# Two-layer attention stack with quantised attention and gated feed-forward

A Trainium2 kernel in raw Bass, and a series of changes to it. Each change is traced through the code, then its result is given.

The kernel loops over four batches, and in each batch over two chunks of 512 tokens, first for layer 0 and layer 1's query, key and value projections, then for the rest of layer 1 and the feed-forward. SP loads weight blocks into w_raw; Pool, ACT and DVE split them into w_hi and w_lo, and PE multiplies with three products per pair of halves. PSUM is used as eight banks whose order of fills is tabulated in FILL; PE raises `filled` for a bank and the engine that drains it raises `emptied`. Attention units run as a software pipeline over steps `s`, in which PE, DVE, ACT and Pool work on different units and meet at semaphores. Counts are cumulative over batches: `Signal.at` adds `b * per_batch` to the count within a batch.

## The inputs

The reference program's inputs, by name, type and shape:

~~~text
x: float32 [4, 1024, 512]
ctx_1024: float32 [4, 64, 512]
fside_Bx16xSxS2_0: float32 [4, 16, 1024, 64]
L0_xattn_wq: float32 [512, 1024]
L0_xattn_bq: float32 [1024]
L0_xattn_wk: float32 [512, 1024]
L0_xattn_bk: float32 [1024]
L0_xattn_wv: float32 [512, 1024]
L0_xattn_bv: float32 [1024]
L0_xattn_wo: float32 [1024, 512]
L0_xattn_bo: float32 [512]
L0_xattn_ln_g: float32 [512]
L0_xattn_ln_b: float32 [512]
L1_xattn_ln1_g: float32 [512]
L1_xattn_ln1_b: float32 [512]
L1_xattn_ln2_g: float32 [512]
L1_xattn_ln2_b: float32 [512]
L1_xattn_ln3_g: float32 [512]
L1_xattn_ln3_b: float32 [512]
L1_xattn_a1_wq: float32 [512, 512]
L1_xattn_a1_wk: float32 [512, 512]
L1_xattn_a1_wv: float32 [512, 512]
L1_xattn_a1_wo: float32 [512, 512]
L1_xattn_a1_bo: float32 [512]
L1_xattn_a2_wq: float32 [512, 512]
L1_xattn_a2_wk: float32 [512, 512]
L1_xattn_a2_wv: float32 [512, 512]
L1_xattn_a2_wo: float32 [512, 512]
L1_xattn_a2_bo: float32 [512]
L1_xattn_ff_w1: float32 [512, 4096]
L1_xattn_ff_b1: float32 [4096]
L1_xattn_ff_w2: float32 [2048, 512]
L1_xattn_ff_b2: float32 [512]
L1_xattn_d_q1: float32 [1]
L1_xattn_d_k1: float32 [1]
L1_xattn_d_v1: float32 [1]
L1_xattn_d_w1: float32 [1]
L1_xattn_d_q2: float32 [1]
L1_xattn_d_k2: float32 [1]
L1_xattn_d_v2: float32 [1]
L1_xattn_d_w2: float32 [1]
~~~

## The kernel

This version passes the check below. Parts that the changes do not touch are left out, as marked.

~~~python
from contextlib import ExitStack
import concourse.bass as bass
from concourse import mybir
F32 = mybir.dt.float32
F32R = mybir.dt.float32r
BF16 = mybir.dt.bfloat16
FP16 = mybir.dt.float16
ALU = mybir.AluOpType
ACT = mybir.ActivationFunctionType
AX = mybir.AxisListType.X
P = 128
B, S, D = 4, 1024, 512
SC = 64
H = 16
DK0, DH = 64, 32
CH = 512
NC = S // CH
NT = CH // P
KT = D // P
PAIRS = H // 2
HG = H // 4
FF = 2048
FT = FF // P
KEYT = S // P
UNITS = HG * NT * 4
ROUND = 12582912.0
HALF = 1024.0
EPS0, EPS1 = 1e-6, 1e-5
Q_LOW, Q_HIGH = -128.0, 127.0
W_HIGH = 255.0
RAW, SPLIT = 2, 2
def weight_blocks():
    def whole(name, row, col):
        return (name, row, col, col + 256)
    blocks = [whole("k0", 0, 0), whole("k0", 0, 512), whole("v0", 0, 0), whole("v0", 0, 512),
              whole("k2", 0, 0), whole("v2", 0, 0)]
    for _ in range(NC):
        blocks += [whole("q0", 0, 0), whole("q0", 0, 512), whole("o0", 0, 0), whole("o0", 512, 0),
                   whole("q1", 0, 0), whole("k1", 0, 0), whole("v1", 0, 0)]
    for _ in range(NC):
        blocks += [whole("o1", 0, 0), whole("q2", 0, 0), whole("o2", 0, 0)]
        up = [("f1", 0, 256 * i, FF + 256 * i) for i in range(FF // 256)]
        down = [whole("f2", 512 * j, 0) for j in range(FF // 512)]
        blocks += up[0:4] + down[0:1] + up[4:6] + down[1:2] + up[6:8] + down[2:4]
    return blocks
BLOCKS = weight_blocks()
NBLK = len(BLOCKS)
A_BLK = 7
C_BLK = (NBLK - 6 - NC * A_BLK) // NC
FIRST_A = [6 + A_BLK * c for c in range(NC)]
LO_BY_DVE = (1, 2, 3, 4, 5, 6)
HI_BY_ACT = LO_BY_DVE + tuple(n + 4 for n in FIRST_A)
HI_NORM_DVE = (0, 1)
DOWN = (7, 10, 13, 14)
FIRST_C = [6 + NC * A_BLK + C_BLK * c for c in range(NC)]
def before(blocks, n):
    return n - sum(1 for i in blocks if i < n)
def bank_fills():
    fills = [("ctxT", 0), ("k0", 0, 1), ("k0", 1, 2), ("v0", 0, 3), ("k0T", 7), ("v0", 1, 4), ("k2", 5), ("v2", 6), ("k2T", 0)]
    for c in range(NC):
        fills += [("xT", c, k, k) for k in range(KT)]
        for m in range(PAIRS):
            fills += [("q0", c, m, m % 2), ("s0", c, m, 2 + m % 2), ("p0T", c, m, 4 + m % 2), ("c0", c, m, 6 + m % 2)]
        fills += [("o0", c, t, t) for t in range(NT)]
        fills += [("h1T", c, k, 4 + k) for k in range(KT)]
        fills += [("q1", c, m, m) for m in range(KT)]
        fills += [("k1", c, m, 4 + m) for m in range(KT)]
        fills += [("v1", c, t, t) for t in range(NT)]
    for c in range(NC):
        fills += [("s1", c, u, 2 * (u % 3)) for u in range(UNITS)]
        fills += [("p1T", c, u, 4 if u >= UNITS - 7 and u % 2 else 6) for u in range(UNITS)]
        fills += [("a1", c, g, 7) for g in range(HG)]
        fills += [("o1", c, t, t) for t in range(NT)]
        fills += [("h2T", c, k, 4 + k) for k in range(KT)]
        fills += [("q2", c, m, m) for m in range(KT)]
        for t in range(NT):
            fills += [("s2", c, t, 4 + 2 * (t % 2)), ("p2T", c, t, t % 2), ("a2", c, t, 2 + t % 2)]
        fills += [("o2", c, t, t) for t in range(NT)]
        fills += [("h3T", c, k, 4 + k) for k in range(KT)]
        for i in range(FT):
            fills += [("g", c, i, 4 + 2 * (i % 2)), ("a", c, i, 5 + 2 * (i % 2))]
        fills += [("f2", c, t, t) for t in range(NT)]
    place, count = {}, [0] * 8
    for *key, bank in fills:
        place[tuple(key)] = (bank, count[bank])
        count[bank] += 1
    return place, count
FILL, FILLS = bank_fills()
def tmp_order():
    order = []
    for c in range(NC):
        order += [("q0", c, m) for m in range(PAIRS)] + [("h1T", c, k) for k in range(KT)]
    for c in range(NC):
        for kind in ("a1", "h2T", "a2", "h3T"):
            order += [(kind, c, k) for k in range(4)]
    return {key: n for n, key in enumerate(order)}
TMP = tmp_order()
def norm_order():
    order = []
    for c in range(NC):
        for t in range(NT):
            order += [(2 * c, t), (2 * c + 1, t)]
    order += [(j, t) for j in range(2 * NC, 4 * NC) for t in range(NT)]
    return {key: n for n, key in enumerate(order)}
NORM = norm_order()
def block_ends():
# ... lines 107 to 111 left out
    for c in range(NC):
# ... lines 113 to 116 left out
        ends += up[0:4] + down[0:1] + up[4:6] + down[1:2] + up[6:8] + down[2:4]
    return ends, partial
BLOCK_END, PARTIALS = block_ends()
ORDER = {key: n for n, key in enumerate(FILL)}
EARLY = 2
N_CONST = 7 + 9 + 8
class Signal:
    def __init__(self, sem, per_batch, credit=0):
        self.sem, self.per_batch, self.credit = sem, per_batch, credit
    def at(self, b, k):
        assert k + self.credit >= 1
        return b * self.per_batch + (k + self.credit)
def build(nc, a, out):
    ctx = ExitStack()
    with ctx:
        def sb(name, shape, dt=F32):
            return ctx.enter_context(nc.sbuf_tensor(name, shape, dt))
        def sem(name):
            return ctx.enter_context(nc.semaphore(name))
        def signal(name, per_batch, credit=0):
            return Signal(sem(name), per_batch, credit)
        w_raw = [sb(f"w_raw{i}", [P, 4, 512]) for i in range(RAW)]
        w_hi = [sb(f"w_hi{i}", [P, 4, 512], F32R) for i in range(SPLIT)]
        w_lo = [sb(f"w_lo{i}", [P, 4, 512], F32R) for i in range(SPLIT)]
        x = sb("x", [P, NC * NT, D])
        q1 = sb("q1", [P, HG, S], BF16)
        k1 = sb("k1", [P, HG, S], BF16)
        v1 = sb("v1", [P, KEYT, D], BF16)
        ht_hi = sb("ht_hi", [P, KT, CH], F32R)
        ht_lo = sb("ht_lo", [P, KT, CH], F32R)
        tmp = [sb(f"tmp{i}", [P, CH]) for i in range(2)]
        k0_hi = sb("k0_hi", [P, PAIRS, P], F32R)
        k0_lo = sb("k0_lo", [P, PAIRS, P], F32R)
        v0_hi = sb("v0_hi", [P, PAIRS, P], F32R)
        v0_lo = sb("v0_lo", [P, PAIRS, P], F32R)
        k2 = sb("k2", [P, HG, 4 * SC], BF16)
        v2 = sb("v2", [P, PAIRS, 2 * DH], BF16)
        rows = {n: sb(f"row_{n}", [P, a[n].shape[0]]) for n in
                ("L0_xattn_bv", "L0_xattn_bo", "L0_xattn_ln_g", "L0_xattn_ln_b", "L1_xattn_a1_bo",
                 "L1_xattn_a2_bo", "L1_xattn_ff_b2")}
        cols = {n: sb(f"col_{n}", [P, a[n].shape[0] // P]) for n in
                ("L0_xattn_bq", "L0_xattn_bk", "L1_xattn_ln1_g", "L1_xattn_ln1_b", "L1_xattn_ln2_g",
                 "L1_xattn_ln2_b", "L1_xattn_ln3_g", "L1_xattn_ln3_b", "L1_xattn_ff_b1")}
        deltas = ("L1_xattn_d_q1", "L1_xattn_d_k1", "L1_xattn_d_v1", "L1_xattn_d_w1",
                  "L1_xattn_d_q2", "L1_xattn_d_k2", "L1_xattn_d_v2", "L1_xattn_d_w2")
        delta = sb("delta", [P, 8])
        inv = sb("inv", [P, 8])
        scale = sb("scale", [P, 2])
        nscale = sb("nscale", [P, 2])
        unit_v = sb("unit_v", [P, 2])
        bq8 = sb("bq8", [P, PAIRS])
        ident = sb("ident", [P, P])
        ident16 = sb("ident16", [P, P], FP16)
        stats = sb("stats", [P, NT, 6])
        mv = sb("mv", [P, NT, 2])
        ve = sb("ve", [P, NT])
        rstd = sb("rstd", [P, NT])
        mhalf = sb("mhalf", [P, NT])
        mx = [sb(f"row_max{i}", [P, H]) for i in range(2)]
        rs = [sb(f"row_sum{i}", [P, H]) for i in range(NT)]
        rr = [sb(f"row_scale{i}", [P, H]) for i in range(NT)]
        mx1 = sb("mx1", [P, 4])
        nb1 = sb("nb1", [P, 4])
        sum1 = sb("sum1", [P, 8])
        den1 = sb("den1", [P, 8])
        rec1 = sb("rec1", [P, 8])
        def scope(items):
            with ExitStack() as s:
                return [s.enter_context(nc.sbuf_tensor(n, sh, dt)) for n, sh, dt in items]
        _, z = scope([("pad_c0", [P, 2 * PAIRS, CH], F32), ("z", [P, NT, D], F32)])
        c0_hi, c0_lo, q0h0, q0h1, q0l0, q0l1, p0h0, p0h1, p0l0, p0l1, e00, e01, e02, e03, f0, f1 = scope(
            [("c0_hi", [P, PAIRS, CH], F32R), ("c0_lo", [P, PAIRS, CH], F32R)]
            + [(f"q0_{n}", [P, CH], F32R) for n in ("hi0", "hi1", "lo0", "lo1")]
            + [(f"p0_{n}", [P, CH], F32R) for n in ("hi0", "hi1", "lo0", "lo1")]
            + [(f"e0_{i}", [P, NT, 2, SC], F32) for i in range(4)]
            + [(f"fbias{i}", [P, NT, 2, SC], F32) for i in range(2)])
        q0_hi, q0_lo, p0_hi, p0_lo = [q0h0, q0h1], [q0l0, q0l1], [p0h0, p0h1], [p0l0, p0l1]
        e0, fbias = [e00, e01, e02, e03], [f0, f1]
        NE, NH = 8, 4
        bufs = scope([(f"e1_{i}", [P, S], F32) for i in range(NE)] + [(f"w1_{i}", [P, S], FP16) for i in range(NH)]
                     + [(f"w1T_{i}", [P, KEYT, P], BF16) for i in range(8)])
        e1, w1, w1T = bufs[:NE], bufs[NE:NE + NH], bufs[NE + NH:]
        bufs = scope([("q2T", [P, HG, CH], BF16)] + [(f"e2_{i}", [P, H, SC], F32) for i in range(NT)]
                     + [(f"w2_{i}", [P, H * SC], FP16) for i in range(2)] + [(f"w2T_{i}", [P, PAIRS, P], BF16) for i in range(2)])
        q2T, e2, w2, w2T = bufs[0], bufs[1:NT + 1], bufs[NT + 1:NT + 3], bufs[NT + 3:]
        bufs = scope([(f"u_hi{i}", [P, 4, CH], F32R) for i in range(2)] + [(f"u_lo{i}", [P, 4, CH], F32R) for i in range(2)]
                     + [(f"gate{i}", [P, CH], F32) for i in range(2)] + [(f"prod{i}", [P, CH], F32) for i in range(2)])
        u_hi, u_lo, gate, prod = bufs[0:2], bufs[2:4], bufs[4:6], bufs[6:8]
        (ctx_sb, kv_tmp0, kv_tmp1, kv_tmp2, *k_rows) = scope(
            [("ctx_sb", [SC, D], F32)] + [(f"kv_tmp{i}", [P, CH], F32) for i in range(3)] + [(f"k_rows{i}", [SC, D], F32) for i in range(3)])
        (_, _, qt0, qt1) = scope([("pad_z", [P, NT, D], F32), ("pad_q2", [P, 12 * 1024 // 4], F32),
                                  ("qt0", [P, CH], F32), ("qt1", [P, CH], F32)])
        kv_tmp, qt = [kv_tmp0, kv_tmp1, kv_tmp2], [qt0, qt1]
        psum = ctx.enter_context(nc.psum_tensor("psum", [P, 8, 512], F32))
        waits_over = sem("waits_over")
        consts_loaded, consts_ready, ident_ready = sem("consts_loaded"), sem("consts_ready"), sem("ident_ready")
        raw_loaded = [signal(f"raw_loaded{i}", 32 * NBLK // RAW) for i in range(RAW)]
        w_split = signal("w_split", NBLK - len(LO_BY_DVE), 2)
        w_split_dve = signal("w_split_dve", len(LO_BY_DVE))
        w_hi_act = signal("w_hi_act", len(HI_BY_ACT))
        partial = signal("partial", PARTIALS, 1)
        w_hi_done = signal("w_hi_done", NBLK - len(HI_BY_ACT))
        ctx_loaded = signal("ctx_loaded", 16)
        x_loaded = [signal(f"x_loaded{c}", 16) for c in range(NC)]
# ... lines 221 to 235 left out
        rstd_ready = signal("rstd_ready", NC * 4 * NT)
        z_ready = signal("z_ready", NC * 3 * NT)
        qkv1_ready = signal("qkv1_ready", NC * 12)
        maxed1 = signal("maxed1", NC * UNITS)
        nb_ready = signal("nb_ready", NC * UNITS)
        rec_ready = signal("rec_ready", NC * UNITS // 4)
        w1_ready = signal("w1_ready", NC * UNITS)
# ... lines 243 to 250 left out
        def bank(i):
            return psum[:, i, :]
        def wait_filled(eng, b, key):
            i, n = FILL[key]
            eng.wait_ge(filled[i].sem, filled[i].at(b, n + 1))
        def wait_emptied(eng, b, key):
            i, n = FILL[key]
            eng.wait_ge(emptied[i].sem, emptied[i].at(b, n + 1))
        def wait_block_split(eng, b, n):
            if n in LO_BY_DVE:
                eng.wait_ge(w_split_dve.sem, w_split_dve.at(b, LO_BY_DVE.index(n) + 1))
            else:
                eng.wait_ge(w_split.sem, w_split.at(b, before(LO_BY_DVE, n + 1)))
        def wait_block_used(eng, b, n):
            kind, *rest = BLOCK_END[n]
            back = 0 if n >= 0 else 1
            if kind == "partial":
                eng.wait_ge(partial.sem, partial.at(b, rest[0] + 1 - back * PARTIALS))
            else:
                i, m = FILL[BLOCK_END[n]]
                eng.wait_ge(filled[i].sem, filled[i].at(b, m + 1 - back * FILLS[i]))
        def wait_split(eng, b, key):
            eng.wait_ge(tmp_used.sem, tmp_used.at(b, TMP[key] + 1))
        def halves(row, c1, c2, w):
            src = a[w][row:row + 512]
            return [src[:, c1:c1 + 256].rearrange("(k p) n -> p k n", p=P),
                    src[:, c2:c2 + 256].rearrange("(k p) n -> p k n", p=P)]
        W_NAMES = {"q0": "L0_xattn_wq", "k0": "L0_xattn_wk", "v0": "L0_xattn_wv", "o0": "L0_xattn_wo",
# ... lines 279 to 283 left out
        def _(sp):
            with sp.Fori(0, B) as b:
                def load_block(n):
                    wait_block_split(sp, b, n - RAW)
                    name, row, c1, c2 = BLOCKS[n]
                    for i, src in enumerate(halves(row, c1, c2, W_NAMES[name])):
                        sp.dma_start(w_raw[n % RAW][:, :, 256 * i:256 * i + 256], src).then_inc(raw_loaded[n % RAW].sem, 16)
                def load_bias(c, m):
                    n = c * PAIRS + m
                    if n >= 2:
                        wait_emptied(sp, b, ("s0", (n - 2) // PAIRS, (n - 2) % PAIRS))
                    for h in range(2):
                        src = a["fside"][bass.ds(b, 1), 2 * m + h, c * CH:(c + 1) * CH, :]
                        sp.dma_start(fbias[n % 2][:, :, h, :], src.rearrange("o (t p) s -> p (o t) s", p=P)
                                     ).then_inc(f_loaded[n % 2].sem, 16)
                def load_x(c):
                    sp.wait_ge(out_stored[c].sem, out_stored[c].at(b, 0))
                    sp.dma_start(x[:, c * NT:(c + 1) * NT, :],
                                 a["x"][bass.ds(b, 1), c * CH:(c + 1) * CH, :].rearrange("o (t p) d -> p (o t) d", p=P)
                                 ).then_inc(x_loaded[c].sem, 16)
# ... lines 304 to 331 left out
        def _(pool):
# ... lines 333 to 338 left out
            with pool.Fori(0, B) as b:
                def split_hi(n):
                    pool.wait_ge(raw_loaded[n % RAW].sem, raw_loaded[n % RAW].at(b, 32 * (n // RAW + 1)))
                    wait_block_used(pool, b, n - SPLIT)
                    pool.sem_inc(waits_over, 1)
                    pool.tensor_scalar(w_hi[n % SPLIT][:], w_raw[n % RAW][:], 1.0, 0.0, ALU.mult, ALU.add
                                       ).then_inc(w_hi_done.sem, 1)
                def split_lo(n, k=slice(0, 4)):
                    if n in HI_BY_ACT:
                        pool.wait_ge(w_hi_act.sem, w_hi_act.at(b, HI_BY_ACT.index(n) + 1))
                        pool.sem_inc(waits_over, 1)
                    else:
                        pool.wait_ge(w_hi_done.sem, w_hi_done.at(b, before(HI_BY_ACT, n + 1)))
                    ins = pool.tensor_tensor(w_lo[n % SPLIT][:, k], w_raw[n % RAW][:, k], w_hi[n % SPLIT][:, k].bitcast(F32),
                                             ALU.subtract)
                    if k.stop == 4:
                        ins.then_inc(w_split.sem, 1)
                def split(n):
                    split_hi(n)
                    split_lo(n)
                def rsqrt(j, t):
                    pool.wait_ge(var_ready.sem, var_ready.at(b, NORM[j, t] + 1))
                    pool.tensor_tensor(rstd[:, t:t + 1], ve[:, t:t + 1], mhalf[:, t:t + 1], ALU.pow).then_inc(rstd_ready.sem, 1)
                def add_bias(c, bias):
                    xc = x[:, c * NT:(c + 1) * NT, :]
                    row = rows[bias][:].rearrange("p (o d) -> p o d", o=1).broadcast_to((P, NT, D))
                    pool.tensor_tensor(xc, xc, row, ALU.add).then_inc(bias_added.sem, 1)
                def wait_normalised(n):
                    pool.wait_ge(z_ready.sem, z_ready.at(b, n * NT))
                def scale_unit(c, u):
                    n = c * UNITS + u
                    pool.wait_ge(rec_ready.sem, rec_ready.at(b, n // 4 + 1))
                    if u >= NH:
                        wait_filled(pool, b, ("p1T", c, u - NH))
                    pool.sem_inc(waits_over, 1)
                    pool.tensor_scalar(w1[u % NH][:], e1[u % NE][:], rec1[:, u % 8:u % 8 + 1], HALF,
                                       ALU.mult, ALU.add).then_inc(w1_ready.sem, 1)
# ... lines 376 to 439 left out
        def _(act):
# ... lines 441 to 454 left out
            with act.Fori(0, B) as b:
                def to_tmp(key, hi, view=lambda v: v, **kw):
                    n = TMP[key]
                    wait_filled(act, b, key)
                    act.wait_ge(tmp_used.sem, tmp_used.at(b, n + 1 - 2))
                    i = FILL[key][0]
                    if hi is not None:
                        act.activation(hi, view(bank(i)), ACT.Identity, **kw)
                    act.activation(tmp[n % 2][:], bank(i), ACT.Identity, **kw).then_inc(emptied[i].sem, 1)
                def norm_T(kind, c, g, bb):
                    for k in range(KT):
                        key = (kind, c, k)
                        to_tmp(key, None if k in HI_NORM_DVE else ht_hi[:, k, :], scale=cols[g][:, k:k + 1], bias=cols[bb][:, k:k + 1])
                def block_hi(n):
                    act.wait_ge(raw_loaded[n % RAW].sem, raw_loaded[n % RAW].at(b, 32 * (n // RAW + 1)))
                    wait_block_used(act, b, n - SPLIT)
                    act.activation(w_hi[n % SPLIT][:], w_raw[n % RAW][:], ACT.Copy).then_inc(w_hi_act.sem, 1)
                def to_rows(key, dst):
                    wait_filled(act, b, key)
                    i = FILL[key][0]
                    act.activation(dst, bank(i)[0:SC, :], ACT.Copy).then_inc(emptied[i].sem, 1)
# ... lines 476 to 550 left out
        def _(dve):
            steps = [0]
            def link(ins):
                steps[0] += 1
                ins.then_inc(step, 1)
                return ins
            def landed():
                dve.wait_ge(step, steps[0])
            def restart():
                landed()
                dve.sem_clear(step)
                steps[0] = 0
# ... lines 563 to 575 left out
            dve.tensor_copy(ident16[:], ident[:])
            dve.tensor_scalar(nscale[:], scale[:], -1.0, None, ALU.mult).then_inc(consts_ready, 1)
            for s in [tmp_used] + emptied:
                dve.sem_inc(s.sem, s.credit)
            restart()
            with dve.Fori(0, B) as b:
                count = {"qt": 0}
                def emptied_bank(ins, key):
                    return ins.then_inc(emptied[FILL[key][0]].sem, 1)
                def lo_part(lo, v, hi):
                    return dve.tensor_tensor(lo, v, hi.bitcast(F32), ALU.subtract)
                def take_rest(key, hi, lo, view=lambda v: v):
                    wait_emptied(dve, b, key)
                    lo_part(lo, view(tmp[TMP[key] % 2][:]), hi).then_inc(tmp_used.sem, 1)
                def block_lo(n):
                    dve.wait_ge(w_hi_act.sem, w_hi_act.at(b, HI_BY_ACT.index(n) + 1))
                    lo_part(w_lo[n % SPLIT][:], w_raw[n % RAW][:], w_hi[n % SPLIT][:]).then_inc(w_split_dve.sem, 1)
                def quantise(key, width, inv_delta, write):
                    i = FILL[key][0]
                    wait_filled(dve, b, key)
                    t = qt[count["qt"] % 2][:, 0:width]
                    count["qt"] += 1
                    emptied_bank(dve.tensor_scalar(t, bank(i)[:, 0:width], inv_delta, ROUND, ALU.mult, ALU.add), key)
                    wait_emptied(dve, b, key)
                    link(dve.tensor_scalar(t, t, ROUND + Q_LOW, ROUND + Q_HIGH, ALU.max, ALU.min))
                    landed()
                    return write(t)
                def unround(dst, v):
                    return dve.tensor_scalar(dst, v, -ROUND, None, ALU.add)
# ... lines 605 to 640 left out
                def write_k2(t):
                    t = t.rearrange("p (m s) -> p m s", s=SC)
                    for h in range(4):
                        p = slice(32 * h, 32 * h + 32)
                        ins = unround(k2[p, :, SC * h:SC * h + SC], t[p])
                    return ins
                def write_v2(t):
                    t = t.rearrange("p (m h d) -> p m h d", h=2, d=DH)
                    for i, (p, _) in enumerate(parts):
                        ins = unround(v2[p, :, DH * i:DH * i + DH], t[p, :, i, :])
                    return ins
                quantise(("v2",), D, inv[:, 6:7], write_v2).then_inc(kv_ready.sem, 1)
                quantise(("k2T",), HG * SC, inv[:, 5:6], write_k2).then_inc(kv_ready.sem, 1)
                def residual(kind, c, t):
                    key = (kind, c, t)
                    xt = x[:, c * NT + t, :]
                    wait_filled(dve, b, key)
                    return dve.tensor_tensor(xt, bank(FILL[key][0]), xt, ALU.add)
                def variance(c, t, eps):
                    link(dve.bn_stats(stats[:, t, :], x[:, c * NT + t, :]))
                    landed()
                    link(dve.bn_aggr(mv[:, t, :], stats[:, t, :]))
                    landed()
                    dve.tensor_scalar(ve[:, t:t + 1], mv[:, t, 1:2], eps, None, ALU.add).then_inc(var_ready.sem, 1)
                def wait_rstd(j, t):
                    dve.wait_ge(rstd_ready.sem, rstd_ready.at(b, NORM[j, t] + 1))
                def wait_bias(j):
                    dve.wait_ge(bias_added.sem, bias_added.at(b, j + 1))
                def residual_variance(kind, c, t, eps):
                    emptied_bank(residual(kind, c, t), (kind, c, t))
                    wait_emptied(dve, b, (kind, c, t))
                    variance(c, t, eps)
                def normalise(c, j, t):
                    wait_rstd(j, t)
                    dve.tensor_scalar(z[:, t, :], x[:, c * NT + t, :], mv[:, t, 0:1], rstd[:, t:t + 1],
                                      ALU.subtract, ALU.mult).then_inc(z_ready.sem, 1)
                def residual_norm(kind, c, j, steps=range(NT + 1)):
                    for s in steps:
                        if s < NT:
                            residual_variance(kind, c, s, EPS1)
                        if s >= 1:
                            normalise(c, j, s - 1)
                def split_norm_T(kind, c):
                    for k in range(KT):
                        if k in HI_NORM_DVE:
                            wait_emptied(dve, b, (kind, c, k))
                            link(dve.tensor_copy(ht_hi[:, k, :], tmp[TMP[kind, c, k] % 2][:]))
                            landed()
                        take_rest((kind, c, k), ht_hi[:, k, :], ht_lo[:, k, :])
# ... lines 690 to 753 left out
                for c in range(NC):
                    for s in range(UNITS + 15):
                        u = s - 9
                        if 0 <= u < UNITS:
                            wait_filled(dve, b, ("p1T", c, u))
                            if u % 4 == 0 and u >= 8:
                                hg, t = divmod(u // 4 - 2, 4)
                                if t == 3:
                                    wait_filled(dve, b, ("a1", c, hg))
                                else:
                                    dve.wait_ge(w1T_used.sem, w1T_used.at(b, (c * HG + hg) * 3 + t + 1))
                            emptied_bank(dve.tensor_scalar(w1T[u % 8][:].rearrange("p k q -> p (k q)"),
                                                           bank(FILL["p1T", c, u][0]).bitcast(FP16), -HALF, W_HIGH, ALU.add, ALU.min),
                                         ("p1T", c, u))
                        u = s - 1
                        if 0 <= u < UNITS:
                            wait_filled(dve, b, ("s1", c, u))
                            i = FILL["s1", c, u][0]
                            dve.tensor_reduce(mx1[:, u % 4:u % 4 + 1], psum[:, i:i + 2, :].rearrange("p i n -> p (i n)"),
                                              AX, ALU.max).then_inc(maxed1.sem, 1)
                        g = (s - 6) // 4
                        if s >= 6 and (s - 6) % 4 == 0 and g < UNITS // 4:
# ... lines 776 to 822 left out
                    for i in range(FT):
# ... lines 824 to 830 left out
                        if i % 4 == 0 and j >= 2:
                            wait_block_used(dve, b, FIRST_C[c] + DOWN[j - 2])
                        hi, lo = u_hi[j % 2][:, i % 4, :], u_lo[j % 2][:, i % 4, :]
                        link(dve.tensor_copy(hi, prod[i % 2][:]))
# ... lines 835 to 841 left out
        def _(pe):
# ... lines 843 to 846 left out
            with pe.Fori(0, B) as b:
                def wait_empty(key):
                    i, n = FILL[key]
                    pe.wait_ge(emptied[i].sem, emptied[i].at(b, n))
                def wait_bank(i, key):
                    n = sum(1 for k in FILL if FILL[k][0] == i and ORDER[k] < ORDER[key])
                    pe.wait_ge(emptied[i].sem, emptied[i].at(b, n))
                def done(ins, key):
                    return ins.then_inc(filled[FILL[key][0]].sem, 1)
                def wait_block(n):
                    wait_block_split(pe, b, n)
                def part(ins):
                    return ins.then_inc(partial.sem, 1)
                def three(o, s_hi, s_lo, m_hi, m_lo, first, last):
                    pe.matmul(o, s_hi, m_hi, start=first, stop=False)
                    pe.matmul(o, s_hi, m_lo, start=False, stop=False)
                    return pe.matmul(o, s_lo, m_hi, start=False, stop=last)
                def w_cols(n, k, cs):
                    return w_hi[n % SPLIT][:, k, cs], w_lo[n % SPLIT][:, k, cs]
                def feature_major(o, n, cs, width=CH, wait=lambda k: None):
                    for k in range(KT):
                        wait(k)
                        ins = three(o, *w_cols(n, k, cs), ht_hi[:, k, 0:width], ht_lo[:, k, 0:width], k == 0, k == KT - 1)
                    return ins
                def token_major(o, n, t, hi, lo, k0=0, first=True, last=True, wait=lambda k: None, ks=range(4)):
                    q = slice(t * P, t * P + P)
                    for k in ks:
                        wait(k)
                        ins = three(o, hi[:, k0 + k, q], lo[:, k0 + k, q], *w_cols(n, k, slice(0, 512)),
                                    first and k == 0, last and k == 3)
                    return ins
                count = {"z": 0}
                def transposes(kind, c, t, row):
                    for k in range(KT):
                        key = (kind, c, k)
                        if t == 0:
                            wait_empty(key)
                        ins = pe.transpose(bank(FILL[key][0])[:, t * P:t * P + P], row[:, k * P:k * P + P], ident[:])
                        if t == NT - 1:
                            done(ins, key)
                def norm_T(kind, c, t):
                    count["z"] += 1
                    pe.wait_ge(z_ready.sem, z_ready.at(b, count["z"]))
                    transposes(kind, c, t, z[:, t, :])
                def when_split(kind, c, first):
                    return (lambda k: wait_split(pe, b, (kind, c, k))) if first else (lambda k: None)
                pe.wait_ge(ctx_loaded.sem, ctx_loaded.at(b, 16))
                wait_empty(("ctxT",))
                pe.sem_inc(waits_over, 1)
                for k in range(KT):
                    ins = pe.transpose(bank(0)[:, k * SC:k * SC + SC], ctx_sb[:, k * P:k * P + P], ident[0:SC, 0:SC])
                done(ins, ("ctxT",))
                wait_emptied(pe, b, ("ctxT",))
                def context_product(n, key):
                    wait_block(n)
                    wait_empty(key)
                    done(token_major(bank(FILL[key][0]), n, 0, ht_hi, ht_lo), key)
                def transpose_keys(key, rows_of, n_tiles):
                    wait_empty(key)
                    pe.sem_inc(waits_over, 1)
                    for m in range(n_tiles):
                        ins = pe.transpose(bank(FILL[key][0])[:, m * SC:m * SC + SC], rows_of(m), ident[0:SC, 0:SC])
                    done(ins, key)
                context_product(0, ("k0", 0))
                context_product(1, ("k0", 1))
# ... lines 912 to 919 left out
                for c in range(NC):
                    n0 = FIRST_A[c]
                    pe.wait_ge(x_loaded[c].sem, x_loaded[c].at(b, 16))
                    for t in range(NT):
# ... lines 924 to 926 left out
                    for s in range(PAIRS + 5):
                        if s < PAIRS:
# ... lines 929 to 931 left out
                            wait_empty(key)
                            split = (lambda k: wait_emptied(pe, b, ("xT", c, k))) if s == 0 else (lambda k: None)
                            done(feature_major(bank(s % 2), n0 + s // 4, slice(s % 4 * P, s % 4 * P + P), wait=split), key)
                        m = s - 1
                        if 0 <= m < PAIRS:
# ... lines 937 to 939 left out
                            for t in range(NT):
                                q = slice(t * P, t * P + P)
                                ins = three(bank(2 + m % 2)[:, q], q0_hi[m % 2][:, q], q0_lo[m % 2][:, q],
                                            k0_hi[:, m, :], k0_lo[:, m, :], True, True)
                            done(ins, key)
                        m = s - 4
                        if 0 <= m < PAIRS:
# ... lines 947 to 968 left out
                    for s in range(NT + 2):
                        if s < NT:
# ... lines 971 to 973 left out
                            for half in range(s < EARLY, 2):
                                split = (lambda k: wait_emptied(pe, b, ("c0", c, 4 * half + k))) if s == 0 else (lambda k: None)
                                if s == 0:
                                    wait_block(n0 + 2 + half)
                                ins = token_major(bank(s), n0 + 2 + half, s, c0_hi, c0_lo, 4 * half, half == 0, half == 1, split)
                            done(ins, key)
                        if s >= 2:
                            norm_T("h1T", c, s - 2)
                    for i, kind in enumerate(("q1", "k1")):
                        wait_block(n0 + 4 + i)
                        for m in range(HG):
                            key = (kind, c, m)
                            wait_empty(key)
                            done(feature_major(bank(FILL[key][0]), n0 + 4 + i, slice(m * P, m * P + P),
                                               wait=when_split("h1T", c, i == 0 and m == 0)), key)
                    wait_block(n0 + 6)
                    for t in range(NT):
                        key = ("v1", c, t)
                        wait_empty(key)
                        done(token_major(bank(t), n0 + 6, t, ht_hi, ht_lo), key)
                for c in range(NC):
                    pe.wait_ge(qkv1_ready.sem, qkv1_ready.at(b, NC * 12))
                    for i in (1, 3, 5):
                        wait_bank(i, ("s1", c, 0))
                    for s in range(UNITS + 13):
                        if s < UNITS:
                            hg, t, h = s // 16, s // 4 % 4, s % 4
                            p = slice(DH * h, DH * h + DH)
                            q = c * CH + t * P
                            wait_empty(("s1", c, s))
                            for i in range(2):
                                ins = pe.matmul(bank(FILL["s1", c, s][0] + i), q1[p, hg, q:q + P], k1[p, hg, 512 * i:512 * i + 512],
                                                start=True, stop=True)
                            done(ins, ("s1", c, s))
                        u = s - 8
                        if 0 <= u < UNITS:
                            pe.wait_ge(w1_ready.sem, w1_ready.at(b, c * UNITS + u + 1))
                            wait_empty(("p1T", c, u))
                            for k in range(KEYT):
                                ins = pe.transpose(bank(FILL["p1T", c, u][0]).bitcast(FP16)[:, k * P:k * P + P],
                                                   w1[u % NH][:, k * P:k * P + P], ident16[:])
                            done(ins, ("p1T", c, u))
                        g, part4 = divmod(s - 13, 4)
                        if s >= 13 and g < UNITS // 4:
                            hg, t = g // 4, g % 4
                            if part4 == 0:
                                wait_emptied(pe, b, ("p1T", c, 4 * g + 3))
                                if t == 0:
                                    wait_empty(("a1", c, hg))
                            for k in (2 * part4, 2 * part4 + 1):
                                for h in range(4):
                                    hd = DH * (4 * hg + h)
                                    ins = pe.matmul(bank(FILL["a1", c, hg][0])[DH * h:DH * h + DH, t * P:t * P + P], v1[:, k, hd:hd + DH],
                                                    w1T[4 * (g % 2) + h][:, k, :], start=(k == 0), stop=(k == KEYT - 1))
                            if part4 == 3:
                                if t == 3:
                                    done(ins, ("a1", c, hg))
                                else:
                                    ins.then_inc(w1T_used.sem, 1)
                        if s >= UNITS + 4 and (s - UNITS) % 3 == 1 and (s - UNITS - 4) // 3 < EARLY:
                            t = (s - UNITS - 4) // 3
                            if t == 0:
                                wait_emptied(pe, b, ("s1", c, UNITS - 1))
                                wait_block(FIRST_C[c])
                                wait_split(pe, b, ("a1", c, KT - 2))
                            wait_empty(("o1", c, t))
                            token_major(bank(t), FIRST_C[c], t, ht_hi, ht_lo, 0, True, False, ks=range(KT - 1))
                    n0 = FIRST_C[c]
                    for t in range(NT + 2):
                        if t < NT:
                            key = ("o1", c, t)
                            if t == 0:
                                wait_split(pe, b, ("a1", c, HG - 1))
                            if t >= EARLY:
                                wait_empty(key)
                            done(token_major(bank(t), n0, t, ht_hi, ht_lo, first=t >= EARLY,
                                             ks=(KT - 1,) if t < EARLY else range(KT)), key)
                        if t >= 2:
                            norm_T("h2T", c, t - 2)
                    wait_block(n0 + 1)
                    for m in range(HG):
                        key = ("q2", c, m)
                        wait_empty(key)
                        done(feature_major(bank(m), n0 + 1, slice(m * P, m * P + P), wait=when_split("h2T", c, m == 0)), key)
                    pe.wait_ge(q2_ready.sem, q2_ready.at(b, c * HG + HG))
                    for i in (5, 7):
                        wait_bank(i, ("s2", c, 0))
                    for s in range(NT + 4):
                        if s < NT:
                            key = ("s2", c, s)
                            wait_empty(key)
                            for m in range(HG):
                                o = psum[:, FILL[key][0] + m // 2, 256 * (m % 2):256 * (m % 2) + 256]
                                ins = pe.matmul(o, q2T[:, m, s * P:s * P + P], k2[:, m, :], start=True, stop=True)
                            done(ins, key)
                        t = s - 2
                        if 0 <= t < NT:
# ... lines 1071 to 1073 left out
                            for k in range(PAIRS):
                                ins = pe.transpose(bank(t % 2).bitcast(FP16)[:, k * P:k * P + P], w2[t % 2][:, k * P:k * P + P], ident16[:])
                            done(ins, key)
                        t = s - 3
                        if 0 <= t < NT:
# ... lines 1079 to 1081 left out
                            for m in range(PAIRS):
                                p = 64 * (m % 2)
                                ins = pe.matmul(bank(2 + t % 2)[p:p + 64, m // 2 * P:m // 2 * P + P], v2[:, m, :], w2T[t % 2][:, m, :],
                                                start=True, stop=True)
                            done(ins, key)
                        t = s - 4
                        if t >= 0:
# ... lines 1089 to 1096 left out
                    def up(n, i8):
                        wait_block(n)
                        for i2 in range(2):
                            i = 2 * i8 + i2
                            for kind, at in (("g", 256), ("a", 0)):
                                key = (kind, c, i)
                                wait_empty(key)
                                done(feature_major(bank(FILL[key][0]), n, slice(at + i2 * P, at + i2 * P + P),
                                               wait=when_split("h3T", c, i == 0 and kind == "g")), key)
                    def down(n, j):
                        wait_block(n)
                        pe.wait_ge(u_ready.sem, u_ready.at(b, c * FT + 4 * j + 4))
                        for t in range(NT):
                            if j == 0:
                                wait_empty(("f2", c, t))
                            ins = token_major(bank(t), n, t, u_hi[j % 2], u_lo[j % 2], 0, j == 0, j == 3)
                            if j == 3:
                                done(ins, ("f2", c, t))
                        if j < 3:
                            part(ins)
# ... lines 1117 to 1121 left out
NAMES = ["x", "ctx_1024", "fside_Bx16xSxS2_0", "L0_xattn_wq", "L0_xattn_bq", "L0_xattn_wk", "L0_xattn_bk", "L0_xattn_wv",
# ... lines 1123 to 1128 left out
SHORT = {"ctx_1024": "ctx", "fside_Bx16xSxS2_0": "fside"}
def kernel(**inputs):
# ... lines 1131 to 1135 left out
    for name in NAMES:
        v = np.ascontiguousarray(inputs[name])
        arrays[f"in_{name}"] = v
        aps[SHORT.get(name, name)] = nc.dram_tensor(f"in_{name}", v.shape, mybir.dt.from_np(v.dtype), kind="ExternalInput").ap()
    out = nc.dram_tensor("out", (B, S, D), F32, kind="ExternalOutput").ap()
# ... lines 1141 to 1143 left out
~~~

## The check

Each version is built for the chip and then run in the instruction-level simulator with its race detector on. The run must end, and the outputs must be finite and agree with the reference within bounds. A version can fail by a data race (a PSUM bank conflict among them), a semaphore race, a deadlock, NaN or inf, wrong values, a read of memory that it has not written, or a refusal by the build. The simulator fills memory that was never written with NaN and refuses most reads of bytes that still belong to an earlier tile.

## Change 1, to the kernel above

~~~diff
--- before.py
+++ after.py
@@ -1014,22 +1014,20 @@
                                                    w1[u % NH][:, k * P:k * P + P], ident16[:])
                             done(ins, ("p1T", c, u))
                         g, part4 = divmod(s - 13, 4)
-                        if s >= 13 and g < UNITS // 4:
+                        if s >= 13 and part4 == 0 and g < UNITS // 4:
                             hg, t = g // 4, g % 4
-                            if part4 == 0:
-                                wait_emptied(pe, b, ("p1T", c, 4 * g + 3))
-                                if t == 0:
-                                    wait_empty(("a1", c, hg))
-                            for k in (2 * part4, 2 * part4 + 1):
+                            wait_emptied(pe, b, ("p1T", c, 4 * g + 3))
+                            if t == 0:
+                                wait_empty(("a1", c, hg))
+                            for k in range(KEYT):
                                 for h in range(4):
                                     hd = DH * (4 * hg + h)
                                     ins = pe.matmul(bank(FILL["a1", c, hg][0])[DH * h:DH * h + DH, t * P:t * P + P], v1[:, k, hd:hd + DH],
                                                     w1T[4 * (g % 2) + h][:, k, :], start=(k == 0), stop=(k == KEYT - 1))
-                            if part4 == 3:
-                                if t == 3:
-                                    done(ins, ("a1", c, hg))
-                                else:
-                                    ins.then_inc(w1T_used.sem, 1)
+                            if t == 3:
+                                done(ins, ("a1", c, hg))
+                            else:
+                                ins.then_inc(w1T_used.sem, 1)
                         if s >= UNITS + 4 and (s - UNITS) % 3 == 1 and (s - UNITS - 4) // 3 < EARLY:
                             t = (s - UNITS - 4) // 3
                             if t == 0:
~~~

The change issues all KEYT key tiles of a group's a1 matmuls in the one step where part4 is 0, instead of two per step over four steps. Two things are to be checked: whether all four w1T tiles of group g are fully written once PE passes the wait on ("p1T", c, 4 * g + 3), and whether w1T_used and filled still get one increment per group, on its last matmul.

One DVE `tensor_scalar` writes all of `w1T[u % 8]` and increments `emptied` for unit u's bank. Group g reads `w1T[4 * (g % 2) + h]`, which are units 4g to 4g+3. Up to g = 13 all four units use bank 6, so the awaited count includes each of them. For g = 14 and 15 the odd units use bank 4; the even ones stand earlier on DVE, whose queue is strict FIFO (the Trainium skill, PSUM — Partial Sum Buffer), and the kernel above, which passes, already reads k 0 and 1 of all four tiles straight after this same wait. Each tile is written by one instruction, so what holds for k 0 and 1 holds for every k.

`part4` is 0 at s = 13, 17, ..., 73, which makes 16 groups per `c`. Each issues 8 × 4 matmuls, and `ins` is the one with k = 7, h = 3. Matmuls complete in program order (the Trainium skill, TensorE: Matmul & The Clock Gate), so the increment follows all 32 reads. Three groups of each `hg` raise `w1T_used`, as `(c * HG + hg) * 3 + t + 1` counts, and one raises `filled[7]`. The waits stay where they were; each release moves from step 4g+16 to 4g+13.

Verdict: it passes the check.

Result: the version passed the check.

## Change 2, on top of change 1

~~~diff
--- before.py
+++ after.py
@@ -1024,10 +1024,11 @@
                                     hd = DH * (4 * hg + h)
                                     ins = pe.matmul(bank(FILL["a1", c, hg][0])[DH * h:DH * h + DH, t * P:t * P + P], v1[:, k, hd:hd + DH],
                                                     w1T[4 * (g % 2) + h][:, k, :], start=(k == 0), stop=(k == KEYT - 1))
-                            if t == 3:
-                                done(ins, ("a1", c, hg))
-                            else:
-                                ins.then_inc(w1T_used.sem, 1)
+                            if part4 == 3:
+                                if t == 3:
+                                    done(ins, ("a1", c, hg))
+                                else:
+                                    ins.then_inc(w1T_used.sem, 1)
                         if s >= UNITS + 4 and (s - UNITS) % 3 == 1 and (s - UNITS - 4) // 3 < EARLY:
                             t = (s - UNITS - 4) // 3
                             if t == 0:
~~~

The change puts the increments of filled for a1 and of w1T_used under the condition part4 == 3, within the branch that issues a group's matmuls. Two things are to be checked: whether part4 can equal 3 inside the branch that tests part4 == 0, and whether the waits of DVE on w1T_used and on filled for ("a1", c, hg) receive every increment they count.

The branch opens with `if s >= 13 and part4 == 0 and g < UNITS // 4:`, and nothing in it assigns `part4`, which `divmod(s - 13, 4)` set for the step. The inner `part4 == 3` is false for all 16 groups of each `c`. No a1 matmul carries an increment of `w1T_used` or, through `done`, of `filled[7]`.

DVE takes unit 8 at its step 17. There `divmod(u // 4 - 2, 4)` gives hg 0 and t 0, so in batch 0 DVE waits for the first increment of `w1T_used`. PE issued group 0's 32 matmuls at step 13 without it.

DVE therefore stands before the `tensor_scalar` that empties bank 6 of unit 8. PE filled that bank at step 16, and at step 17 `wait_empty` for `("p1T", c, 9)` counts unit 8's release, so PE stops. The `tensor_reduce` of unit 16 comes later in DVE's step 17, so `maxed1` stays at 16 and the engine waiting for it stops too. Those engines wait for DVE, DVE waits for an increment that no instruction holds, and the kernel deadlocks.

Verdict: it deadlocks.

Result: the version deadlocked.

~~~text
DeadlockException: Deadlock detected!
simulate(): machine quiescent with 42 timeline(s) still parked — deadlock:
  core 0 I-2765: parked on SemWait { wait: SyncWait { sync_type: semaphore, id: 148, ant_name: Some("maxed1"), wait_mode: sem_ge_reg, wait_value: None, wait_reg: Some("Activation_tmp_2762") }, receive_overhead_ns: 8 }
  core 0 I-2767: parked on DeviceAcquire { device: Engine { engine: Activation, component: WAIT_STAGE }, role: OTHER, parts: DeviceParts { mask: 65535, mode: 0 } }
  core 0 I-412: parked on SemWait { wait: SyncWait { sync_type: semaphore, id: 106, ant_name: Some("w_split"), wait_mode: sem_ge_reg, wait_value: None, wait_reg: Some("SP_tmp_409") }, receive_overhead_ns: 0 }
[cut]
~~~

## Change 3, to the kernel above

~~~diff
--- before.py
+++ after.py
@@ -1025,11 +1025,10 @@
                                     hd = DH * (4 * hg + h)
                                     ins = pe.matmul(bank(FILL["a1", c, hg][0])[DH * h:DH * h + DH, t * P:t * P + P], v1[:, k, hd:hd + DH],
                                                     w1T[4 * (g % 2) + h][:, k, :], start=(k == 0), stop=(k == KEYT - 1))
-                            if part4 == 3:
-                                if t == 3:
-                                    done(ins, ("a1", c, hg))
-                                else:
-                                    ins.then_inc(w1T_used.sem, 1)
+                            if t == 3:
+                                done(ins, ("a1", c, hg))
+                            else:
+                                ins.then_inc(w1T_used.sem, 1)
                         if s >= UNITS + 4 and (s - UNITS) % 3 == 1 and (s - UNITS - 4) // 3 < EARLY:
                             t = (s - UNITS - 4) // 3
                             if t == 0:
~~~

The change removes the part4 == 3 condition, so each of a group's four steps increments w1T_used or, where t is 3, filled for a1. Two things are to be checked: whether w1T_used reaches the count DVE waits for only after the last matmul reading those w1T tiles, and whether filled for bank 7 advances by one per ("a1", c, hg), as FILL assumes.

Group 0 runs over PE steps 13 to 16: `part4` 0 issues k 0 and 1, and `part4` 3 issues k 6 and 7. With t at 0 each step now ends in an increment of `w1T_used`, four for the group. Before DVE rewrites `w1T[0]` for unit 8 it waits for `(c * HG + hg) * 3 + t + 1`, which is 1 in batch 0. Step 13 satisfies that, after k 1.

DVE's other wait for unit 8 is on the transposes of `("p1T", c, 8)`, which PE issues at step 16 ahead of that step's a1 matmuls. It orders DVE behind k 0 to 5 only. The next PE instruction, k 6 with h 0, reads `w1T[0]`, and no wait places DVE's write behind that read. This is a data race on `w1T[0]`.

At bank 7, t = 3 calls `done` four times for one `("a1", c, hg)`, where `FILL` counts one, so `filled[7]` runs three ahead. That second fault starts with group 3 at step 25, after the race at unit 8.

Verdict: it fails with a data race.

Result: the version failed with a data race.

~~~text
RaceCondition: Single-core race (core 0)
WRITE(w1T_0) without proper synchronization with prior op READ(w1T_0) which is PE instruction #1259, but this WRITE is only synchronized with PE instructions through #1258.
Prior Instruction I-9255 :  PE Matmult out=[dt.float32@psum_set+3584:[[4096, 32], [1, 128]]] in=[dt.bfloat16@w1T_0_set+768:[[1024, 128], [1, 128]], dt.bfloat16@v1_set+3072:[[4096, 128], [1, 32]]] start_tensor_calc=False stop_tensor_calc=False tile_size=(128, 32) tile_position=(0, 0) 
[cut]
~~~

## Change 4, to the kernel above

~~~diff
--- before.py
+++ after.py
@@ -886,7 +886,7 @@
                             done(ins, key)
                 def norm_T(kind, c, t):
                     count["z"] += 1
-                    pe.wait_ge(z_ready.sem, z_ready.at(b, count["z"]))
+                    pe.wait_ge(z_ready.sem, count["z"])
                     transposes(kind, c, t, z[:, t, :])
                 def when_split(kind, c, first):
                     return (lambda k: wait_split(pe, b, (kind, c, k))) if first else (lambda k: None)
~~~

The change makes PE's norm_T wait for z_ready at count["z"] alone, without the per-batch offset that z_ready.at adds. Two things are to be checked: whether in every batch b the wait passes only after normalise has written z[:, t, :] for that batch, and whether any other wait of PE before transposes orders its read of z behind that write.

`z_ready` is declared with `NC * 3 * NT`, 24 increments per batch and no credit, and its count runs on over the batches. `count["z"]` is a Python counter over a loop body that is emitted once, so every batch waits for the same values from 1 to 24. In batch 0 they name the right writes. In batch 1 the first `norm_T("h1T", c, s - 2)` waits for 1, which batch 0 already supplied, while this batch's write of `z[:, 0, :]` is increment 25. The wait passes at once.

PE arrives there directly behind the products of `o0` tile 2. The wait left in `transposes` before its first read of z is `wait_empty` on bank 4, whose preceding fill in `bank_fills` is `("p0T", 0, 6)`; DVE makes that release before this batch's `normalise`, so it says nothing of this batch's write of `z[:, 0, :]`. On the other side, `normalise` waits for Pool's `rstd_ready`, and Pool's `rsqrt` for DVE's `var_ready`, neither of which PE's transposes raise. PE's read and DVE's write of `z[:, 0, :]` in batch 1 are unordered both ways, so z is raced on and the read can precede the write.

Verdict: it fails with a data race.

Result: the version failed with a data race.

~~~text
RaceCondition: Single-core race (core 0)
WRITE(z) without proper synchronization with prior op READ(z) which is PE instruction #5521, but this WRITE is only synchronized with PE instructions through #5496.
Prior Instruction I-7968 :  PE Matmult wait:S[emptied4]>=R[PE_tmp_7871] out=[dt.float32@psum_set+2048:[[4096, 128], [1, 128]]] in=[dt.float32@ident_set:[[128, 128], [1, 128]], dt.float32@z_set:[[2048, 128], [1, 128]]] start_tensor_calc=True stop_tensor_calc=True is_transpose=True tile_size=(128, 128) tile_position=(0, 0) 
[cut]
~~~
